# A change to a kernel

A Trainium2 kernel in Tile for eight cores. Each change is traced through the code before it is run; then its result is given, and at the end why.

## The inputs

From the reference program:

~~~python
kernel_name = 'mk_seq_preln_d1_jaxref_r4_0fe826'
_drawn_inputs = setup_float32
def setup_float32(seed: int=0):
    np.random.seed(seed)
    _w = jnp.asarray
    def _L0_attn_setup():
        import jax, jax.numpy as jnp
        import numpy as np
        N_HEADS = 16
        key = jax.random.key(0)
        ks = jax.random.split(key, 6)
        B, C, E = (2, 512, 256)
        s = 1.0 / np.sqrt(E)
        return {'x': jax.random.normal(ks[0], (B, C, E), jnp.float32), 'Wq': jax.random.normal(ks[1], (E, E), jnp.float32) * s, 'Wk': jax.random.normal(ks[2], (E, E), jnp.float32) * s, 'Wv': jax.random.normal(ks[3], (E, E), jnp.float32) * s, 'Wo': jax.random.normal(ks[4], (E, E), jnp.float32) * s, 'bo': jnp.zeros((E,), jnp.float32)}
    _L0_attn_in = _L0_attn_setup()
    def _L0_ffn_setup():
        import jax, jax.numpy as jnp
        import numpy as np
        BLOCK_SIZE = 32
        FP6_E2M3_MAX = 7.5
        def _build_fp6_e2m3_grid():
            vals = set()
            for bits in range(64):
                s = bits >> 5 & 1
                e = bits >> 3 & 3
                m = bits & 7
                v = m / 8.0 if e == 0 else (1.0 + m / 8.0) * 2.0 ** (e - 1)
                vals.add(-v if s else v)
            return np.array(sorted(vals), dtype=np.float32)
        _GRID = jnp.asarray(_build_fp6_e2m3_grid())
        def _nearest_on_grid(x, grid):
            idx = jnp.clip(jnp.searchsorted(grid, x), 0, grid.shape[0] - 1)
            idx_lo = jnp.maximum(idx - 1, 0)
            v_hi = grid[idx]
            v_lo = grid[idx_lo]
            return jnp.where(jnp.abs(x - v_lo) <= jnp.abs(x - v_hi), v_lo, v_hi)
        def _mx_quantize(t, eps=1e-30):
            rows, K = t.shape
            blocks = t.reshape(rows, K // BLOCK_SIZE, BLOCK_SIZE)
            scales = jnp.maximum(jnp.max(jnp.abs(blocks), axis=-1) / FP6_E2M3_MAX, eps)
            q = _nearest_on_grid(blocks / scales[..., None], _GRID)
            return (q, scales)
        key = jax.random.key(0)
        k1, k2, k3 = jax.random.split(key, 3)
        x = jax.random.normal(k1, (8, 2048, 256), dtype=jnp.float32)
        weight = jax.random.normal(k2, (256, 256), dtype=jnp.float32) * 0.02
        bias = jax.random.normal(k3, (256,), dtype=jnp.float32) * 0.02
        return {'x': x, 'weight': weight, 'bias': bias}
    _L0_ffn_in = _L0_ffn_setup()
    _d = {'L0_attn_x': _L0_attn_in['x'], 'L0_attn_Wq': _L0_attn_in['Wq'], 'L0_attn_Wk': _L0_attn_in['Wk'], 'L0_attn_Wv': _L0_attn_in['Wv'], 'L0_attn_Wo': _L0_attn_in['Wo'], 'L0_attn_bo': _L0_attn_in['bo'], 'L0_ffn_weight': _L0_ffn_in['weight'], 'L0_ffn_bias': _L0_ffn_in['bias']}
    _x0 = _d['L0_attn_x']
    _d['L0_attn_x'] = jax.random.normal(jax.random.fold_in(jax.random.key(0), 1), (4, 2048, 256), dtype=_x0.dtype)
    del _x0
    return _d
def setup_float32(seed=0):
    import zlib
    import numpy as np
    out = dict(_drawn_inputs(seed))
    spreads = {'L0_attn_bo': (0.0, 0.1)}
    factors = {'L0_ffn_bias': 2.938}
    for name, (base, spread) in spreads.items():
        noise = np.random.default_rng([zlib.crc32(name.encode()), seed]).standard_normal(out[name].shape)
        drawn = base * np.exp(spread * noise) if base else spread * noise
        out[name] = jnp.asarray(drawn.astype(out[name].dtype))
    for name, factor in factors.items():
        out[name] = (out[name] * factor).astype(out[name].dtype)
    return out
def setup_inputs():
    return {k: jnp.asarray(v).astype(jnp.bfloat16) for k, v in setup_float32(0).items()}
~~~

## The kernel

This version passes the check below. Lines that stand in the diff are not repeated here, as marked.

~~~python
from concourse import mybir
import concourse.bass as bass
from concourse.kernels.custom_comms.mesh import tile_mesh_allgather_device
A = mybir.AluOpType
F = mybir.dt.float32
B = mybir.dt.bfloat16
# ... lines 7 to 30 stand in the diff
    with (
# ... lines 32 to 62 stand in the diff
                                pattern=[[1, 64]], channel_multiplier=-1)
        fillreg = nc.gpsimd.snap(nc.gpsimd.partition_id() % 2 * 1065353216)
        nc.gpsimd.affine_select(out=mask[64:128], in_=mask[64:128], compare_op=A.not_equal, fill=fillreg, base=0,
# ... lines 66 to 88 stand in the diff
            cur = t[:].bitcast(F)
            for i in range(3):
                a = wp.tile([128, n], F, name=f"rs_a{n}")
                eng.tensor_tensor(a[:], cur, cur, op=A.mult)
                eng.tensor_tensor(a[:], a[:], vh[:], op=A.mult)
                eng.tensor_scalar(a[:], a[:], -0.5, 1.5, op0=A.mult, op1=A.add)
                eng.tensor_tensor(y, cur, a[:], op=A.mult)
                cur = y
# ... lines 97 to 151 stand in the diff
            sc = wp.tile([128, 8], F, name=tag + "sc")
            nc.vector.tensor_scalar(sc[:], bm[:], 1.0 / 7.5, 1e-30, op0=A.mult, op1=A.max)
            ri = wp.tile([128, 8], F, name=tag + "ri")
            nc.vector.reciprocal(ri[:], sc[:])
            t = wp.tile([128, 256], F, name=tag + "t")
            t3 = t[:].rearrange("p (b k) -> p b k", k=32)
            eng.tensor_tensor(t3, v3, ri[:].unsqueeze(2).broadcast_to([128, 8, 32]), op=A.mult)
            c = wp.tile([128, 256], F, name=tag + "c")
            nc.vector.tensor_single_scalar(c[:].bitcast(I), t[:].bitcast(I), 0x7F800000, op=A.bitwise_and)
            nc.vector.tensor_scalar(c[:], c[:], 1.0, 1.5 * 2.0**20, op0=A.max, op1=A.mult)
            u = wp.tile([128, 256], F, name=tag + "u")
            eng.tensor_tensor(u[:], t[:], c[:], op=A.add)
            eng.tensor_tensor(u[:], u[:], c[:], op=A.subtract)
# ... lines 165 to 252 stand in the diff
            bob = cp.tile([128, 256], F, name="bob")
# ... lines 254 to 310 stand in the diff
~~~

## The check

Each version is built for the chip and then run in the instruction-level simulator with its race detector on. The run must end, and the outputs must be finite and agree with the reference within bounds. A version can fail by a data race, a semaphore race, a deadlock, NaN or inf, wrong values, a read of memory that it has not written, or a refusal by the build. The simulator fills memory that was never written with NaN and refuses most reads of bytes that still belong to an earlier tile. Tile gives a tile its slot at its first write; tiles of one tag take their slots in the order in which the code first writes them, while other ready work may be reordered; a deadlock over slots is found when the kernel is built.

## Change 1, to the kernel above

~~~diff
--- before.py
+++ after.py
@@ -7,24 +7,18 @@
 I = mybir.dt.int32
 AF = mybir.ActivationFunctionType
 X = mybir.AxisListType.X
+ET = mybir.EngineType
 GROUPS = [list(range(8))]
 NT = 16
 EPS = 1e-5
 VW = 18
+CHUNKS = [[0, 1], [2, 3], [4, 5], [6], [7]]
+LAG = 2
 def input_shard_spec():
     return {"L0_attn_x": (("core_a", "core_b"), None, None)}
-def diag_units():
-    return [
-        [(0, 0, 512)],
-        [(1, 128, 384), (5, 384, 128)],
-        [(2, 128, 384), (6, 384, 128)],
-        [(3, 256, 256), (4, 256, 256)],
-    ]
 def kernel(tc, ins, outs):
     nc = tc.nc
     out = outs[0]
-    pid = nc.partition_id()
-    par = nc.snap(pid % 2) if hasattr(nc, "snap") else pid % 2
     x = ins["L0_attn_x"]
     wts = {n: ins["L0_attn_W" + n] for n in "qkvo"}
     wf, bo, bf = ins["L0_ffn_weight"], ins["L0_attn_bo"], ins["L0_ffn_bias"]
@@ -32,31 +26,42 @@
         tc.sbuf_pool(name="cst", bufs=1) as cp,
         tc.sbuf_pool(name="wk", bufs=2) as wp,
         tc.psum_pool(name="ps", bufs=1) as pp,
+        tc.manual_schedule(engines={ET.PE, ET.Activation}),
     ):
+        par = nc.sync.snap(nc.sync.partition_id() % 2)
         xall = cp.tile([128, NT, 256], B, name="xall")
         xv = x[0].rearrange("(t h r) e -> r h t e", h=2, r=64)
-        for half in range(2):
-            ts = slice(8 * half, 8 * half + 8)
-            nc.sync.dma_start(out=xall[0:64, ts, :], in_=xv[:, bass.ds(par, 1), ts, :])
-            nc.sync.dma_start(out=xall[64:128, ts, :], in_=xv[:, bass.ds(1 - par, 1), ts, :])
-        w = {}
-        for n in "qkvo":
-            w[n] = cp.tile([128, 2, 256], B, name="w" + n)
-            nc.scalar.dma_start(out=w[n][:], in_=wts[n].rearrange("(k p) n -> p k n", p=128))
-        wfs = cp.tile([128, 2, 256], B, name="wfs")
-        nc.scalar.dma_start(out=wfs[:], in_=wf.rearrange("(k p) n -> p k n", p=128))
-        bo1 = cp.tile([1, 256], B, name="bo1")
-        nc.scalar.dma_start(out=bo1[:], in_=bo[:].rearrange("(o n) -> o n", o=1))
-        bf1 = cp.tile([1, 256], B, name="bf1")
-        nc.scalar.dma_start(out=bf1[:], in_=bf[:].rearrange("(o n) -> o n", o=1))
         xq = cp.tile([128, 8, 256], B, name="xq")
         xqv = x[0].rearrange("(u b h r) e -> b r h u e", b=2, h=2, r=64)
+        w = {n: cp.tile([128, 2, 256], B, name="w" + n) for n in "qkvo"}
+        wfs = cp.tile([128, 2, 256], B, name="wfs")
+        def load_x(a, b):
+            nc.sync.dma_start(out=xall[0:64, a:b, :], in_=xv[:, bass.ds(par, 1), a:b, :])
+            nc.sync.dma_start(out=xall[64:128, a:b, :], in_=xv[:, bass.ds(1 - par, 1), a:b, :])
+        load_x(0, 4)
+        load_x(4, 8)
+        load_x(8, 16)
+        for n in "kqvo":
+            nc.scalar.dma_start(out=w[n][:], in_=wts[n].rearrange("(k p) n -> p k n", p=128))
+        nc.gpsimd.dma_start(out=wfs[:], in_=wf.rearrange("(k p) n -> p k n", p=128))
+        bo1 = cp.tile([1, 256], B, name="bo1")
+        nc.gpsimd.dma_start(out=bo1[:], in_=bo[:].rearrange("(o n) -> o n", o=1))
+        bf1 = cp.tile([1, 256], B, name="bf1")
+        nc.gpsimd.dma_start(out=bf1[:], in_=bf[:].rearrange("(o n) -> o n", o=1))
         for b in range(2):
             nc.sync.dma_start(out=xq[64 * b : 64 * b + 64, :, :], in_=xqv[b][:, bass.ds(par, 1), :, :])
         ident = cp.tile([128, 128], B, name="ident")
         nc.gpsimd.memset(ident[:], 0.0)
         nc.gpsimd.affine_select(out=ident[:], in_=ident[:], compare_op=A.not_equal, fill=1.0, base=0,
                                 pattern=[[-1, 128]], channel_multiplier=1)
+        pm = cp.tile([128, 2], F, name="pm")
+        it = cp.tile([128, 1], I, name="it")
+        nc.gpsimd.iota(it[:], pattern=[[0, 1]], base=0, channel_multiplier=1)
+        nc.vector.tensor_scalar(it[:], it[:], 4, 1, op0=A.logical_shift_right, op1=A.bitwise_and)
+        nc.vector.tensor_copy(pm[:, 1:2], it[:])
+        nc.vector.tensor_scalar(pm[:, 0:1], pm[:, 1:2], -1.0, 1.0, op0=A.mult, op1=A.add)
+        epsc = cp.tile([128, 1], F, name="epsc")
+        nc.vector.memset(epsc[:], EPS)
         mask = cp.tile([128, 64], B, name="mask")
         nc.gpsimd.memset(mask[:], 1.0)
         nc.gpsimd.affine_select(out=mask[0:64], in_=mask[0:64], compare_op=A.is_ge, fill=0.0, base=0,
@@ -66,23 +71,17 @@
                                 pattern=[[0, 64]], channel_multiplier=0)
         ones = cp.tile([1, 128], B, name="ones")
         nc.gpsimd.memset(ones[:], 1.0)
-        pm = cp.tile([128, 2], F, name="pm")
-        it = cp.tile([128, 1], I, name="it")
-        nc.gpsimd.iota(it[:], pattern=[[0, 1]], base=0, channel_multiplier=1)
-        nc.vector.tensor_scalar(it[:], it[:], 4, 1, op0=A.logical_shift_right, op1=A.bitwise_and)
-        nc.vector.tensor_copy(pm[:, 1:2], it[:])
-        nc.vector.tensor_scalar(pm[:, 0:1], pm[:, 1:2], -1.0, 1.0, op0=A.mult, op1=A.add)
         vaug = cp.tile([128, NT, 16, VW], B, name="vaug")
-        nc.gpsimd.memset(vaug[:, :, :, 16:18], 1.0)
-        NPH = 3
+        nc.gpsimd.memset(vaug[:, 0:4, :, 16:18], 1.0)
         phs = []
-        for i in range(NPH):
-            ph = cp.tile([128, 2, 4, 128], B, name=f"ph{i}")
-            nc.gpsimd.memset(ph[:, :, :, 0:64], 0.0)
+        for i in range(6):
+            ph = cp.tile([128, 2, 2, 2, 128], B, name=f"ph{i}")
+            nc.gpsimd.memset(ph[:, :, :, :, 0:64], 0.0)
             phs.append(ph)
+        nc.gpsimd.memset(vaug[:, 4:16, :, 16:18], 1.0)
         def rsqrt(eng, y, v, n):
             vh = wp.tile([128, n], F, name=f"rs_v{n}")
-            eng.tensor_scalar(vh[:], v, EPS, None, op0=A.add)
+            eng.tensor_scalar(vh[:], v, 1.0, EPS, op0=A.mult, op1=A.add)
             t = wp.tile([128, n], I, name=f"rs_t{n}")
             nc.vector.tensor_single_scalar(t[:], vh[:].bitcast(I), 1, op=A.logical_shift_right)
             nc.vector.tensor_scalar(t[:], t[:], -1.0, 1597463007.0, op0=A.mult, op1=A.add)
@@ -97,55 +96,82 @@
         xnT = cp.tile([128, 2, NT * 128], B, name="xnT")
         kT = cp.tile([128, 2, NT * 128], B, name="kT")
         qT = cp.tile([128, 2, 2, 1024], B, name="qT")
-        def stage_in(half):
-            t0 = 8 * half
-            st = wp.tile([128, 8, 6], F, name="st")
-            mv = wp.tile([128, 8, 2], F, name="mv")
-            for i in range(8):
+        xT4 = xnT[:].rearrange("p e (t r) -> p e t r", r=128)
+        def stage_in(g):
+            t0 = 4 * g
+            early = g == 0
+            st = wp.tile([128, 4, 6], F, name="st")
+            mv = wp.tile([128, 4, 2], F, name="mv")
+            for i in range(4):
                 nc.vector.bn_stats(st[:, i], xall[:, t0 + i])
                 nc.vector.bn_aggr(mv[:, i], st[:, i])
-            rs = wp.tile([128, 8], F, name="rs")
-            rsqrt(nc.vector, rs[:], mv[:, :, 1], 8)
-            xn = wp.tile([128, 8, 256], B, name="xn")
-            for i in range(8):
+            rs = wp.tile([128, 4], F, name="rs")
+            if early:
+                nc.scalar.activation(rs[:], mv[:, :, 1], AF.Sqrt, bias=epsc[:])
+                nc.vector.reciprocal(rs[:], rs[:])
+                dummy = wp.tile([128, 1], F, name="dummy")
+                nc.scalar.activation(dummy[:], epsc[:], AF.Exp)
+            else:
+                rsqrt(nc.gpsimd, rs[:], mv[:, :, 1], 4)
+            xn = wp.tile([128, 4, 256], B, name="xn")
+            for i in range(4):
                 nc.vector.tensor_scalar(xn[:, i], xall[:, t0 + i], mv[:, i, 0:1], rs[:, i : i + 1],
                                         op0=A.subtract, op1=A.mult)
-            for q4 in range(2):
-                ta = t0 + 4 * q4
-                tp = pp.tile([128, 2, 512], B, name="tp", tag="m", bufs=1)
-                for i in range(4):
+            if not early:
+                yield 2
+            tp = pp.tile([128, 2, 512], B, name="tp", tag="m", bufs=1)
+            for i in range(4):
+                for e in range(2):
+                    nc.tensor.transpose(tp[:, e, 128 * i : 128 * i + 128],
+                                        xn[:, i, 128 * e : 128 * e + 128], ident[:])
+            cs = slice(128 * t0, 128 * t0 + 512)
+            if early:
+                nc.vector.tensor_copy(xnT[:, 0, cs], tp[:, 0])
+                nc.scalar.copy(xnT[:, 1, cs], tp[:, 1])
+            else:
+                nc.vector.tensor_copy(xnT[:, :, cs], tp[:])
+            yield 1
+            if early:
+                ps2 = pp.tile([128, 2, 512], F, name="psk0", tag="s", bufs=3)
+            for m in range(2):
+                if early:
+                    ps = ps2[:, m]
+                else:
+                    ps = pp.tile([128, 512], F, name="psk", tag="m", bufs=1)[:]
+                for e in range(2):
+                    nc.tensor.matmul(ps, lhsT=w["k"][:, e, 128 * m : 128 * m + 128], rhs=xnT[:, e, cs],
+                                     start=e == 0, stop=e == 1)
+                if early:
+                    nc.scalar.copy(kT[:, m, cs], ps)
+                else:
+                    nc.vector.tensor_copy(kT[:, m, cs], ps)
+                yield 1
+            qs = slice(256 * g, 256 * g + 256)
+            psq = pp.tile([128, 2, 512] if early else [128, 2, 256], F, name="psq0" if early else "psq",
+                          tag="s" if early else "m", bufs=3 if early else 1)
+            for m in range(2):
+                for e in range(2):
+                    nc.tensor.matmul(psq[:, m, 0:256], lhsT=w["q"][:, e, 128 * m : 128 * m + 128],
+                                     rhs=xT4[:, e, t0 : t0 + 4, 0:64], start=e == 0, stop=e == 1)
+            for hp in range(2):
+                nc.vector.tensor_scalar(qT[:, hp, :, qs], psq[:, :, 0:256], pm[:, hp : hp + 1],
+                                        None, op0=A.mult)
+            yield 1
+            if early:
+                psv2 = pp.tile([128, 2, 512], F, name="psv0", tag="s", bufs=3)
+            for t2 in range(2):
+                if early:
+                    ps = psv2[:, t2].rearrange("p (t n) -> p t n", n=256)
+                else:
+                    ps = pp.tile([128, 2, 256], F, name="psv", tag="m", bufs=1)[:]
+                t = t0 + 2 * t2
+                for i in range(2):
                     for e in range(2):
-                        nc.tensor.transpose(tp[:, e, 128 * i : 128 * i + 128],
-                                            xn[:, 4 * q4 + i, 128 * e : 128 * e + 128], ident[:])
-                nc.vector.tensor_copy(xnT[:, :, 128 * ta : 128 * ta + 512], tp[:])
-            xT4 = xnT[:].rearrange("p e (t r) -> p e t r", r=128)
-            for m in range(2):
-                ps = pp.tile([128, 512], F, name="psq", tag="m", bufs=1)
-                for e in range(2):
-                    nc.tensor.matmul(ps[:], lhsT=w["q"][:, e, 128 * m : 128 * m + 128],
-                                     rhs=xT4[:, e, t0 : t0 + 8, 0:64], start=e == 0, stop=e == 1)
-                for hp in range(2):
-                    nc.vector.tensor_scalar(qT[:, hp, m, 512 * half : 512 * half + 512], ps[:], pm[:, hp : hp + 1],
-                                            None, op0=A.mult)
-            for m in range(2):
-                for n in range(2):
-                    ps = pp.tile([128, 512], F, name="psk", tag="m", bufs=1)
-                    cs = slice(128 * t0 + 512 * n, 128 * t0 + 512 * n + 512)
-                    for e in range(2):
-                        nc.tensor.matmul(ps[:], lhsT=w["k"][:, e, 128 * m : 128 * m + 128], rhs=xnT[:, e, cs],
-                                         start=e == 0, stop=e == 1)
-                    nc.vector.tensor_copy(kT[:, m, cs], ps[:])
-            for t2 in range(4):
-                ps = pp.tile([128, 2, 256], F, name="psv", tag="m", bufs=1)
-                for i in range(2):
-                    t = t0 + 2 * t2 + i
-                    for e in range(2):
-                        nc.tensor.matmul(ps[:, i], lhsT=xnT[:, e, 128 * t : 128 * t + 128], rhs=w["v"][:, e],
-                                         start=e == 0, stop=e == 1)
-                t = t0 + 2 * t2
-                nc.vector.tensor_copy(vaug[:, t : t + 2, :, 0:16],
-                                      ps[:].rearrange("p t (h d) -> p t h d", d=16))
-        def quantize(eng, v, vb, xd, tag):
+                        nc.tensor.matmul(ps[:, i], lhsT=xnT[:, e, 128 * (t + i) : 128 * (t + i) + 128],
+                                         rhs=w["v"][:, e], start=e == 0, stop=e == 1)
+                nc.vector.tensor_copy(vaug[:, t : t + 2, :, 0:16], ps.rearrange("p t (h d) -> p t h d", d=16))
+                yield 1
+        def quantize(eng, v, xd, tag):
             v3 = v.rearrange("p (b k) -> p b k", k=32)
             bm = wp.tile([128, 8], F, name=tag + "bm")
             nc.vector.tensor_reduce(bm[:], v3, axis=X, op=A.max, apply_absolute_value=True)
@@ -165,88 +191,9 @@
             eng.tensor_tensor(xd.rearrange("p (b k) -> p b k", k=32), u[:].rearrange("p (b k) -> p b k", k=32),
                               sc[:].unsqueeze(2).broadcast_to([128, 8, 32]), op=A.mult)
         wdT = cp.tile([128, 2, 256], B, name="wdT")
-        def stage_w():
-            for m in range(2):
-                wv = wp.tile([128, 256], F, name="wv")
-                nc.gpsimd.tensor_copy(wv[:], wfs[:, m])
-                wd = wp.tile([128, 256], B, name="wd")
-                quantize(nc.gpsimd, wv[:], None, wd[:], "qw")
-                tp = pp.tile([128, 2, 128], B, name="tpw", tag="m", bufs=1)
-                for e in range(2):
-                    nc.tensor.transpose(tp[:, e], wd[:, 128 * e : 128 * e + 128], ident[:])
-                nc.vector.tensor_copy(wdT[:, :, 128 * m : 128 * m + 128], tp[:])
-        cnt = [0]
-        def attention(c, ctxs):
-            for g in range(4):
-                m, hp = g // 2, g % 2
-                heads = [8 * m + 2 * s + hp for s in range(4)]
-                ctx = pp.tile([128, 4, 4, 17], F, name="ctx", tag="ctx", bufs=1)
-                units = [[(t, 0, 512)] for t in range(8 * c)]
-                units += [[(8 * c + t, o, n) for t, o, n in u] for u in diag_units()]
-                units.append(None)
-                first = True
-                todo = []
-                for u in units:
-                    for pr in range(2):
-                        todo.append((u, pr))
-                total = {}
-                for idx, (u, pr) in enumerate(todo):
-                    S = pp.tile([128, 2, 512], F, name="S", tag="s", bufs=3)
-                    if u is None:
-                        segs = [(8 * c + t, 64 * t, 64) for t in (1, 3, 5, 7)]
-                    else:
-                        segs = u
-                    for j in range(2):
-                        s = 2 * pr + j
-                        col = 0
-                        for t, o, n in segs:
-                            nc.tensor.matmul(
-                                S[:, j, col : col + n],
-                                lhsT=kT[32 * s : 32 * s + 32, m, 128 * t : 128 * t + 128],
-                                rhs=qT[32 * s : 32 * s + 32, hp, m, 512 * c + o : 512 * c + o + n],
-                                start=True, stop=True, skip_group_check=True)
-                            col += n
-                    if u is None:
-                        P = phs[cnt[0] % NPH]
-                        cnt[0] += 1
-                        nc.scalar.activation(P[:, :, :, 64:128],
-                                             S[:, :, 0:256].rearrange("p h (t k) -> p h t k", k=64),
-                                             AF.Exp, scale=1.0 / 16.0)
-                        pv = P[:, :, :, 64:128].rearrange("p h t k -> p (h t) k")
-                        nc.gpsimd.tensor_tensor(pv, pv, mask[:].unsqueeze(1).broadcast_to([128, 8, 64]), op=A.mult)
-                        parts = [(8 * c + t, t // 2, (lambda j, i=i, P=P: P[:, j, i, :]))
-                                 for i, t in enumerate((1, 3, 5, 7))]
-                    else:
-                        P = wp.tile([128, 2, 512], B, name="P", bufs=4)
-                        nc.scalar.activation(P[:], S[:], AF.Exp, scale=1.0 / 16.0)
-                        parts = []
-                        col = 0
-                        for t, o, n in segs:
-                            tl = t - 8 * c
-                            if tl >= 0 and tl % 2 == 0:
-                                pv = P[:, :, col : col + 64]
-                                nc.gpsimd.tensor_tensor(pv, pv, mask[:].unsqueeze(1).broadcast_to([128, 2, 64]),
-                                                        op=A.mult)
-                            for k in range(n // 128):
-                                parts.append((t, o // 128 + k,
-                                              (lambda j, cc=col + 128 * k, P=P: P[:, j, cc : cc + 128])))
-                            col += n
-                    for j in range(2):
-                        s = 2 * pr + j
-                        h = heads[s]
-                        for pi, (t, qt, f) in enumerate(parts):
-                            nc.tensor.matmul(ctx[:, qt, s, :], lhsT=f(j), rhs=vaug[:, t, h, 0:17],
-                                             start=first, stop=idx == len(todo) - 1, skip_group_check=True)
-                            first = False
-                ri = wp.tile([128, 4, 4], F, name="ri")
-                nc.vector.reciprocal(ri[:], ctx[:, :, :, 16])
-                cv = ctxs[:].rearrange("p q (m s r d) -> p q m r s d", m=2, s=4, r=2)[:, :, m, hp]
-                for qt in range(4):
-                    nc.vector.tensor_tensor(cv[:, qt], ctx[:, qt, :, 0:16],
-                                            ri[:, qt].unsqueeze(2).broadcast_to([128, 4, 16]), op=A.mult)
         xres = cp.tile([128, 8, 256], F, name="xres")
         bfb = cp.tile([128, 256], F, name="bfb")
-        def stage_bias():
+        def stage_w():
             ps = pp.tile([128, 2, 256], F, name="psb", tag="m", bufs=1)
             nc.tensor.matmul(ps[:, 0], lhsT=ones[:], rhs=bo1[:], start=True, stop=True)
             nc.tensor.matmul(ps[:, 1], lhsT=ones[:], rhs=bf1[:], start=True, stop=True)
@@ -254,57 +201,218 @@
             nc.vector.tensor_copy(bob[:], ps[:, 0])
             nc.vector.tensor_copy(bfb[:], ps[:, 1])
             nc.gpsimd.tensor_tensor(xres[:], xq[:], bob[:].unsqueeze(1).broadcast_to([128, 8, 256]), op=A.add)
+            yield 1
+            wds = []
+            for m in range(2):
+                wv = wp.tile([128, 256], F, name="wv")
+                nc.gpsimd.tensor_copy(wv[:], wfs[:, m])
+                wd = wp.tile([128, 256], B, name="wd")
+                quantize(nc.gpsimd, wv[:], wd[:], "qw")
+                wds.append(wd)
+            yield 4
+            for m in range(2):
+                tp = pp.tile([128, 2, 128], B, name="tpw", tag="m", bufs=1)
+                for e in range(2):
+                    nc.tensor.transpose(tp[:, e], wds[m][:, 128 * e : 128 * e + 128], ident[:])
+                nc.vector.tensor_copy(wdT[:, :, 128 * m : 128 * m + 128], tp[:])
+                yield 1
         every = cp.tile([128, 8, 8, 256], B, name="every")
         ov = out.rearrange("n (u b h r) e -> u b r n h e", u=8, b=2, h=2, r=64)
-        def post(c, ctxs):
-            for qt in range(4):
-                u = 4 * c + qt
-                tp = pp.tile([128, 2, 128], B, name="tpc", tag="m", bufs=1)
-                for e in range(2):
-                    nc.tensor.transpose(tp[:, e], ctxs[:, qt, 128 * e : 128 * e + 128], ident[:])
-                cT = wp.tile([128, 2, 128], B, name="cT")
-                nc.vector.tensor_copy(cT[:], tp[:])
-                ps = pp.tile([128, 256], F, name="pso", tag="m", bufs=1)
-                for e in range(2):
-                    nc.tensor.matmul(ps[:], lhsT=cT[:, e], rhs=w["o"][:, e], start=e == 0, stop=e == 1)
-                x1 = wp.tile([128, 256], F, name="x1")
-                nc.vector.tensor_tensor(x1[:], ps[:], xres[:, u], op=A.add)
-                st = wp.tile([128, 6], F, name="st2")
-                mv = wp.tile([128, 2], F, name="mv2")
-                nc.vector.bn_stats(st[:], x1[:])
-                nc.vector.bn_aggr(mv[:], st[:])
-                rs = wp.tile([128, 1], F, name="rs2")
-                rsqrt(nc.vector, rs[:], mv[:, 1:2], 1)
-                xn = wp.tile([128, 256], F, name="xn2")
-                nc.vector.tensor_scalar(xn[:], x1[:], mv[:, 0:1], rs[:], op0=A.subtract, op1=A.mult)
-                x1b = wp.tile([128, 256], F, name="x1b")
-                nc.gpsimd.tensor_tensor(x1b[:], x1[:], bfb[:], op=A.add)
-                xd = wp.tile([128, 256], B, name="xd")
-                quantize(nc.vector, xn[:], None, xd[:], "qx")
-                tp = pp.tile([128, 2, 128], B, name="tpx", tag="m", bufs=1)
-                for e in range(2):
-                    nc.tensor.transpose(tp[:, e], xd[:, 128 * e : 128 * e + 128], ident[:])
-                xT = wp.tile([128, 2, 128], B, name="xT")
-                nc.vector.tensor_copy(xT[:], tp[:])
-                ps = pp.tile([128, 256], F, name="psf", tag="m", bufs=1)
-                for e in range(2):
-                    nc.tensor.matmul(ps[:], lhsT=xT[:, e], rhs=wdT[:, e], start=e == 0, stop=e == 1)
-                mine = wp.tile([128, 256], B, name="mine")
-                nc.vector.tensor_tensor(mine[:], ps[:], x1b[:], op=A.add)
-                tile_mesh_allgather_device(tc, every[:, u], mine[:], repeat="R p f -> S p R f") \
-                    if False else tile_mesh_allgather_device(tc, every[:, u], mine[:], "R p f -> S p R f",
-                                                             replica_groups=GROUPS)
-                for b in range(2):
-                    for h in range(2):
-                        nc.sync.dma_start(out=ov[u, b][:, :, h, :],
-                                          in_=every[64 * b : 64 * b + 64, u].rearrange("r (n h) e -> r n h e", h=2)[:, :, h, :])
-        stage_in(0)
-        ctxa = cp.tile([128, 4, 256], B, name="ctxa")
-        ctxb = cp.tile([128, 4, 256], B, name="ctxb")
-        attention(0, ctxa)
-        stage_in(1)
-        stage_w()
-        stage_bias()
-        post(0, ctxa)
-        attention(1, ctxb)
-        post(1, ctxb)
+        ctxs = [cp.tile([128, 256], B, name=f"ctxs{i}") for i in range(8)]
+        def post(u, tail):
+            eng = nc.vector if tail else nc.gpsimd
+            tp = pp.tile([128, 2, 128], B, name="tpc", tag="m", bufs=1)
+            for e in range(2):
+                nc.tensor.transpose(tp[:, e], ctxs[u][:, 128 * e : 128 * e + 128], ident[:])
+            cT = wp.tile([128, 2, 128], B, name="cT")
+            nc.vector.tensor_copy(cT[:], tp[:])
+            yield 1
+            ps = pp.tile([128, 256], F, name="pso", tag="m", bufs=1)
+            for e in range(2):
+                nc.tensor.matmul(ps[:], lhsT=cT[:, e], rhs=w["o"][:, e], start=e == 0, stop=e == 1)
+            x1 = wp.tile([128, 256], F, name="x1")
+            nc.vector.tensor_tensor(x1[:], ps[:], xres[:, u], op=A.add)
+            st = wp.tile([128, 6], F, name="st2")
+            mv = wp.tile([128, 2], F, name="mv2")
+            nc.vector.bn_stats(st[:], x1[:])
+            nc.vector.bn_aggr(mv[:], st[:])
+            rs = wp.tile([128, 1], F, name="rs2")
+            if tail:
+                nc.scalar.activation(rs[:], mv[:, 1:2], AF.Sqrt, bias=epsc[:])
+                nc.vector.reciprocal(rs[:], rs[:])
+            else:
+                rsqrt(nc.gpsimd, rs[:], mv[:, 1:2], 1)
+            xn = wp.tile([128, 256], F, name="xn2")
+            nc.vector.tensor_scalar(xn[:], x1[:], mv[:, 0:1], rs[:], op0=A.subtract, op1=A.mult)
+            x1b = wp.tile([128, 256], F, name="x1b")
+            nc.gpsimd.tensor_tensor(x1b[:], x1[:], bfb[:], op=A.add)
+            xd = wp.tile([128, 256], B, name="xd")
+            quantize(eng, xn[:], xd[:], "qx")
+            yield 6
+            tp = pp.tile([128, 2, 128], B, name="tpx", tag="m", bufs=1)
+            for e in range(2):
+                nc.tensor.transpose(tp[:, e], xd[:, 128 * e : 128 * e + 128], ident[:])
+            xT = wp.tile([128, 2, 128], B, name="xT")
+            nc.vector.tensor_copy(xT[:], tp[:])
+            yield 1
+            ps = pp.tile([128, 256], F, name="psf", tag="m", bufs=1)
+            for e in range(2):
+                nc.tensor.matmul(ps[:], lhsT=xT[:, e], rhs=wdT[:, e], start=e == 0, stop=e == 1)
+            mine = wp.tile([128, 256], B, name="mine")
+            nc.vector.tensor_tensor(mine[:], ps[:], x1b[:], op=A.add)
+            tile_mesh_allgather_device(tc, every[:, u], mine[:], "R p f -> S p R f", replica_groups=GROUPS)
+            for b in range(2):
+                for h in range(2):
+                    eng = nc.sync if (b == 0 or not tail) else nc.scalar
+                    eng.dma_start(out=ov[u, b][:, :, h, :],
+                                  in_=every[64 * b : 64 * b + 64, u].rearrange("r (n h) e -> r n h e", h=2)[:, :, h, :])
+            yield 1
+        rounds = []
+        for c, qts in enumerate(CHUNKS):
+            for m in range(2):
+                rs = []
+                full = []
+                for t in range(2 * qts[-1] + 1):
+                    f = min(q for q in qts if 2 * q >= t)
+                    full.append([t, f, qts[-1] + 1 - f])
+                banks, cur, used = [], [], 0
+                for seg in sorted(full, key=lambda s: -s[2] if len(qts) > 1 else -s[0]):
+                    if used + seg[2] > 4:
+                        banks.append(cur)
+                        cur, used = [], 0
+                    cur.append(tuple(seg))
+                    used += seg[2]
+                banks.append(cur)
+                H = dict(c=c, m=m, kind="half", qts=qts)
+                Fs = [dict(c=c, m=m, kind="full", qts=qts, segs=b, hp=hp) for hp in range(2) for b in banks]
+                rs = [H] + Fs if c == len(CHUNKS) - 1 else Fs[:-1] + [H] + Fs[-1:]
+                rs[0]["first"] = True
+                rs[-1]["last"] = True
+                rounds += rs
+        phc = [0]
+        def emit_S(rd):
+            c, m, qts = rd["c"], rd["m"], rd["qts"]
+            rd["S"] = [pp.tile([128, 2, 512], F, name="S", tag="s", bufs=3) for _ in range(2)]
+            mm = []
+            if rd["kind"] == "half":
+                nq = len(qts)
+                for hp in range(2):
+                    for i, q in enumerate(qts):
+                        mm.append((hp, 2 * q + 1, (hp * nq + i) * 64, 128 * q + 64, 64))
+                rd["cols"] = 2 * nq * 64
+            else:
+                col = 0
+                for t, f, n in rd["segs"]:
+                    mm.append((rd["hp"], t, col, 128 * f, 128 * n))
+                    col += 128 * n
+                rd["cols"] = col
+            for hp, t, col, q0, n in mm:
+                for s in range(4):
+                    nc.tensor.matmul(
+                        rd["S"][s // 2][:, s % 2, col : col + n],
+                        lhsT=kT[32 * s : 32 * s + 32, m, 128 * t : 128 * t + 128],
+                        rhs=qT[32 * s : 32 * s + 32, hp, m, q0 : q0 + n],
+                        start=True, stop=True, skip_group_check=True)
+        def emit_exp(rd):
+            qts = rd["qts"]
+            nq = len(qts)
+            rd["P"] = []
+            for pr in range(2):
+                S = rd["S"][pr]
+                if rd["kind"] == "half":
+                    P = phs[phc[0] % len(phs)]
+                    phc[0] += 1
+                    v = P[:, :, :, 0:nq, 64:128]
+                    nc.scalar.activation(v, S[:, :, 0 : rd["cols"]].rearrange("p s (h q k) -> p s h q k", h=2, q=nq),
+                                         AF.Exp, scale=1.0 / 16.0)
+                    for s in range(2):
+                        pv = P[:, s, :, 0:nq, 64:128]
+                        nc.vector.tensor_tensor(
+                            pv, pv, mask[:].unsqueeze(1).unsqueeze(1).broadcast_to([128, 2, nq, 64]), op=A.mult)
+                else:
+                    P = wp.tile([128, 2, 512], B, name="P", bufs=7)
+                    nc.scalar.activation(P[:, :, 0 : rd["cols"]], S[:, :, 0 : rd["cols"]], AF.Exp, scale=1.0 / 16.0)
+                    col = 0
+                    for t, f, n in rd["segs"]:
+                        if t == 2 * f:
+                            pv = P[:, :, col : col + 64]
+                            nc.gpsimd.tensor_tensor(pv, pv, mask[:].unsqueeze(1).broadcast_to([128, 2, 64]),
+                                                    op=A.mult)
+                        col += 128 * n
+                rd["P"].append(P)
+        ctx_of = {}
+        def emit_PV(rd):
+            c, m, qts = rd["c"], rd["m"], rd["qts"]
+            nq = len(qts)
+            first = rd.get("first", False)
+            if first:
+                ctx_of[0] = pp.tile([128, nq, 8, 17], F, name="ctx", tag="ctx", bufs=1)
+            ctx = ctx_of[0]
+            todo = []
+            for s in range(4):
+                P = rd["P"][s // 2]
+                if rd["kind"] == "half":
+                    for hp in range(2):
+                        for i, q in enumerate(qts):
+                            todo.append((i, 2 * s + hp, 2 * q + 1, P[:, s % 2, hp, i, :]))
+                else:
+                    col = 0
+                    for t, f, n in rd["segs"]:
+                        for k in range(n):
+                            todo.append((f - qts[0] + k, 2 * s + rd["hp"], t, P[:, s % 2, col : col + 128]))
+                            col += 128
+            last = rd.get("last", False)
+            for i, hh, t, lhsT in todo:
+                nc.tensor.matmul(ctx[:, i, hh, :], lhsT=lhsT, rhs=vaug[:, t, 8 * m + hh, 0:17],
+                                 start=first, stop=last, skip_group_check=True)
+                first = False
+            if last:
+                ri = wp.tile([128, nq, 8], F, name="ri")
+                nc.vector.reciprocal(ri[:], ctx[:, :, :, 16])
+                for i, q in enumerate(qts):
+                    nc.vector.tensor_tensor(
+                        ctxs[q][:, 128 * m : 128 * m + 128].rearrange("p (h d) -> p h d", d=16), ctx[:, i, :, 0:16],
+                        ri[:, i].unsqueeze(2).broadcast_to([128, 8, 16]), op=A.mult)
+                if m == 1:
+                    for q in qts:
+                        bg.append([post(q, c == len(CHUNKS) - 1), 0])
+        bg = []
+        def run_bg(r, steps):
+            while steps:
+                for item in bg:
+                    if item[1] <= r:
+                        try:
+                            item[1] = r + next(item[0])
+                        except StopIteration:
+                            bg.remove(item)
+                        steps -= 1
+                        break
+                else:
+                    return
+        for _ in stage_in(0):
+            pass
+        stages = {g: [stage_in(g), 0] for g in (1, 2, 3)}
+        bg.append(stages[1])
+        bg.append([stage_w(), 1])
+        cur = 0
+        for r, rd in enumerate(rounds):
+            if rd["c"] != cur:
+                cur = rd["c"]
+                need = stages.get(cur)
+                if need in bg:
+                    for _ in need[0]:
+                        pass
+                    bg.remove(need)
+                if cur + 1 in stages:
+                    bg.append(stages[cur + 1])
+            emit_S(rd)
+            emit_exp(rd)
+            if r >= LAG:
+                emit_PV(rounds[r - LAG])
+            run_bg(r, 2)
+        for rd in rounds[-LAG:]:
+            emit_PV(rd)
+        r = len(rounds)
+        while bg:
+            run_bg(r, 1)
+            r += 1
~~~

### Trace

1. Inventory, in diff order.
- Header: `ET`, `CHUNKS`, `LAG = 2`; `diag_units` and the engine-neutral `par` go.
- Setup: `tc.manual_schedule` for PE and Activation; `par` snapped on sync; loads respread over sync, scalar and gpsimd; `pm`/`it` moved up; new `epsc`; six `ph` buffers `[128,2,2,2,128]`; the `vaug` ones memset split in two.
- `rsqrt`: EPS as second operand.
- `stage_in(g)`: a generator over four tiles; group 0 uses tag "s" and a Sqrt activation.
- `stage_w`: absorbs the bias work. `post(u, tail)`: a generator per query block.
- Attention: `rounds`, `emit_S`, `emit_exp`, `emit_PV`, `run_bg`.

2. PSUM space. Tag "m": `tp` 2·512·2 = 2048 B, `psk` 512·4 = 2048 B, `psq`/`psv` 2·256·4 = 2048 B: one bank. Tag "s": `[128,2,512]` F is two banks, three slots, six. Tag "ctx": at most 2·8·17·4 = 1088 B, one bank. The sum is exactly eight.

3. SBUF. `every` 32 KiB; `xall`, `xnT`, `kT`, `qT`, `xres` 8 KiB each; `vaug` 9 KiB; `ph` 6·2 KiB; `P` 7·2 KiB; the remainder is 1 to 4 KiB tiles. The total stays far under 208 KiB.

4. Registers. `par` belongs to sync, and `bass.ds(par, 1)` and `bass.ds(1 - par, 1)` occur only in `nc.sync.dma_start`. `fillreg` keeps its own gpsimd snap. No engine uses another's register.

5. Does group 0 collide on a bank? `tensor_copy(xnT[:, 0, cs], tp[:, 0])` on VectorE and `scalar.copy(xnT[:, 1, cs], tp[:, 1])` on ScalarE read one 2 KiB bank, and the Trainium skill (PSUM) counts even two readers as a collision. Both act on the same tile `tp`, however, and Tile orders any same-bank pair of engines within a tensor. `psk0` and `psv0` give each half its own bank.

6. Score matmuls use row tiles: `kT[32*s : 32*s+32]` goes to `S[s // 2][:, s % 2]`. For s = 0..3 the banks are (0,0), (0,1), (1,0), (1,1), so within a round no bank receives two row tiles. When a slot is reused, its earlier exp read lies between.

7. Coverage of the causal structure. Chunk [0,1]: `full` is (0,0,2), (1,1,1), (2,1,1), used = 4, one bank of segments; the half round adds t = 1 for q0 and t = 3 for q1. Chunk [2,3]: t 0..4 have n = 2, t 5 and 6 have n = 1; 12 units, three banks of segments. Chunk [7]: t 0..14, banks of 4,4,4,3. Mask: `t == 2 * f` is true for t = 4 (f = 2) and t = 6 (f = 3), false for t = 5. Each q gets full tiles 0..2q and the half tile 2q+1, as needed.

8. Columns. Half: `(hp * nq + i) * 64` for nq = 2 runs 0..192, `cols` 256, all written before exp. Chunk [6] has 13 units, so its last bank holds one: `cols` = 128; exp writes `P[:, :, 0:128]` and PV reads only 128. No unwritten P byte is read. In `ph`, `0:64` is zeroed at setup and `64:128` comes from exp; for nq = 1 only index 0 is read.

9. Is the activation's view legal? `v = P[:, :, :, 0:nq, 64:128]` has four free dims, against three before. The Trainium skill (SBUF) describes an operand as one start address with a 4-D tensor layout. Moreover the strides for s, h, q are 512, 256, 128, which collapse at nq = 2, and s,h collapse at nq = 1. The VectorE mask multiply is split by `s`, leaving three free dims. The printed lines do not show the exact limit for this builder; a small doubt remains.

10. Accumulation. `start=first` is set only on the first matmul of a (chunk, m); it clears the bank over four quadrants, and later matmuls overwrite where the bit is clear and add otherwise. Head hh = 2s + hp matches `pm` selecting 16-row halves in each 32-row strip, and `vaug[:, t, 8*m + hh]`. For the last chunk the half round goes first; its lhsT still has 128 columns, zeros included, so all partitions are written.

11. Can the fixed PE and ACT order deadlock on slots? PE in round r: S(r), PV(r-2), background. ACT: exp(r). S tiles 2r, 2r+1 take slots freed by tiles 2r-3, 2r-2, read by exps of rounds r-2 and r-1. If every round used `P`, P tiles 2r, 2r+1 need 2r-7, 2r-6 freed, from rounds r-4 and r-3; PV(r-3) is issued in round r-1, before S(r). Half rounds use `phs`, so they only relax this; six `ph` cover three half rounds. `ctx` with one slot: the reciprocal and multiplies follow the last PV in code and need only PE work already issued.

12. Do interleaved generators hold the single "m" slot across a yield? `tp`, `psk`, `psq`, `psv`, `psb`, `tpw`, `tpc`, `pso`, `tpx`, `psf` are each written and copied out before the next `yield`. `wds` holds two `wd` tiles across `yield 4`, and the pool has two.

13. Are background results emitted before their readers? Chunk 0 has 6 rounds. r=0: stage 1 begins. r=1: `psb`, `xres`. r=2: stage 1 `tp`, then the weight quantize, due again at 6. r=3, 4: `psk`; r=5: `psq`. r=6: the chunk changes, stage 1 drains its `psv` steps, stage 2 is appended; `stage_w` does its first transpose. r=7: PV(5) appends posts 0 and 1; `stage_w`, ahead in `bg`, completes `wdT`. Post 0 starts then, reads `xres` at r=9 and `wdT` much later. Stages 2 and 3 are drained likewise when `cur` becomes 2 and 3; chunk [6] needs t up to 13 and chunk [7] up to 15, within stage 3's tiles 12..15. At `cur` = 4, `stages.get` gives None, not in `bg`.

14. Posts overlapping: one chunk yields at most two, and chunks 1, 2, 3 last 14, 22, 18 rounds while a post waits about 9, so double-buffered `x1b` and `xd` suffice. The closing loop raises `r` until `bg` empties, so each post runs out.

15. Engine rules and values. The gpsimd calls in `rsqrt`, `quantize` and `x1b` take SBUF operands only; PSUM reads are on VectorE and ScalarE. `bias=epsc[:]` is `[128,1]`, memset earlier. Sqrt then reciprocal gives the same rstd within its measured ulps. `dummy` is written and never read, which harms nothing.

16. Weighing. No certain fault has appeared. The riskiest new accesses are the two-engine read of `tp`, closed by its being one tile with bank-level ordering, and the fixed PE order against slots, closed by `if r >= LAG: emit_PV(rounds[r - LAG])` with `bufs=7`. What remains is the builder's acceptance of the four-free-dim exp and of `manual_schedule`. The forecast is a pass.

Verdict before the run: it passes the check (chance of passing: 82 in 100).

### Result

The version passed the check.

## Why change 1 passed

A near version read memory that it had not written, or went out of bounds:

~~~text
concourse.bass_interp.WorkerFailure: Worker process crashed during simulation: 1 (exit code 1), 2 (exit code 1), 3 (exit code 1), 4 (exit code 1), 5 (exit code 1), 6 (exit code 1), 7 (exit code 1), 8 (exit code 1)
Worker 1 raised RuntimeError: Attempt to read data for sbuf tensor xres_175 (id: 32) accessed memory that's uninitialized
(The other workers' errors are in this exception's `raised`, and on stderr.)
~~~

From that version to this one:

~~~diff
--- before.py
+++ after.py
@@ -195,4 +195,12 @@
         bfb = cp.tile([128, 256], F, name="bfb")
         def stage_w():
+            ps = pp.tile([128, 2, 256], F, name="psb", tag="m", bufs=1)
+            nc.tensor.matmul(ps[:, 0], lhsT=ones[:], rhs=bo1[:], start=True, stop=True)
+            nc.tensor.matmul(ps[:, 1], lhsT=ones[:], rhs=bf1[:], start=True, stop=True)
+            bob = cp.tile([128, 256], F, name="bob")
+            nc.vector.tensor_copy(bob[:], ps[:, 0])
+            nc.vector.tensor_copy(bfb[:], ps[:, 1])
+            nc.gpsimd.tensor_tensor(xres[:], xq[:], bob[:].unsqueeze(1).broadcast_to([128, 8, 256]), op=A.add)
+            yield 1
             wds = []
             for m in range(2):
@@ -209,12 +217,4 @@
                 nc.vector.tensor_copy(wdT[:, :, 128 * m : 128 * m + 128], tp[:])
                 yield 1
-            ps = pp.tile([128, 2, 256], F, name="psb", tag="m", bufs=1)
-            nc.tensor.matmul(ps[:, 0], lhsT=ones[:], rhs=bo1[:], start=True, stop=True)
-            nc.tensor.matmul(ps[:, 1], lhsT=ones[:], rhs=bf1[:], start=True, stop=True)
-            bob = cp.tile([128, 256], F, name="bob")
-            nc.vector.tensor_copy(bob[:], ps[:, 0])
-            nc.vector.tensor_copy(bfb[:], ps[:, 1])
-            nc.gpsimd.tensor_tensor(xres[:], xq[:], bob[:].unsqueeze(1).broadcast_to([128, 8, 256]), op=A.add)
-            yield 1
         every = cp.tile([128, 8, 8, 256], B, name="every")
         ov = out.rearrange("n (u b h r) e -> u b r n h e", u=8, b=2, h=2, r=64)
@@ -394,4 +394,5 @@
         stages = {g: [stage_in(g), 0] for g in (1, 2, 3)}
         bg.append(stages[1])
+        bg.append([stage_w(), 1])
         cur = 0
         for r, rd in enumerate(rounds):
@@ -405,6 +406,4 @@
                 if cur + 1 in stages:
                     bg.append(stages[cur + 1])
-                if cur == 1:
-                    bg.append([stage_w(), 0])
             emit_S(rd)
             emit_exp(rd)
~~~

The order of the background generators is the easiest thing to break. Tile orders a read after a write only when the code has emitted the write first, and `yield` makes that order depend on the round counter. `post` reads `xres` in `nc.vector.tensor_tensor(x1[:], ps[:], xres[:, u], op=A.add)`; the only writer is the gpsimd add inside `stage_w`.

Here `bg.append([stage_w(), 1])` stands before the loop and the bias work is the first step, so `xres` and `bfb` are written in round 1. Chunk 0 has 6 rounds, post 0 joins in round 7 and its second step reads `xres` in round 9.

In the near version `stage_w` joined `bg` only when `cur` became 1, in round 6, with the bias step last. After the quantize and `yield 4` it was due at 10, its transposes at 10 and 11, the bias step no earlier than 12. Post 0 reached its `xres` read in round 8. The message names exactly that tensor as uninitialized; that post 0 was the reader is likely, since no instruction is printed. The round numbers are counted by hand from the code. The rule comes from the code and Tile's access tracking; the message confirms it.

On a chip. No chip run of this version is shown, and a pass in the simulator leaves that open.

The trace in hindsight. The forecast was right. Step 13 decided it: it puts `psb` and `xres` in round 1 and post 0's read "at r=9", and both recount exactly. One statement of step 13 is false, without effect on the verdict: stages 2 and 3 are not drained when `cur` becomes 2 and 3. Stage 2 emits its last `psv` step in round 13, and chunk [4, 5] begins in round 20. Stage 3 emits its last in round 27, and chunk [6] begins in round 42. Both have left `bg` by then, so `if need in bg` drains only stage 1. Step 3 is loose as well: its remainder also holds tiles below 1 KiB, such as the `ctxs` tiles of 512 B, and the total stays far under the limit. Recounted and holding: eight banks in step 2, the round counts 14, 22 and 18 in step 14, and the slot distances in step 11. Step 16 ranked the two-engine read of `tp` and the fixed PE order above the generator order, though the near version failed at the latter; step 13 had already closed it. The pass settles the doubts of steps 9 and 16 for this builder: the exp into the four-free-dim view and `manual_schedule` are accepted. No step rested on left-out lines in a way that mattered.

To carry over. When straight-line kernel code is turned into generators interleaved by a round counter, count for each constant tile the round in which its writer is emitted and the round of its first reader; a wait cannot order a read emitted before its write.
